# A change to a kernel

A Trainium2 kernel in Tile for eight cores. Each change is traced through the code before it is run; then its result is given, and at the end why.

## The inputs

From the reference program:

~~~python
kernel_name = 'mk_early_fusion_d1_tok_img1024_r4_10bf60'
~~~

The reference program's inputs, by name, type and shape, before any split over the cores:

~~~text
x: bfloat16 [32, 256, 64, 2]
txt: bfloat16 [32, 77, 256]
L0_tok_log_dt: bfloat16 [256]
L0_tok_inv_A_real: bfloat16 [256, 64]
L0_tok_A_imag: bfloat16 [256, 64]
L0_tok_B_ri: bfloat16 [256, 64, 2]
L0_attn_w_attn: bfloat16 [256, 768]
L0_attn_b_attn: bfloat16 [768]
L0_attn_w_proj: bfloat16 [256, 256]
L0_attn_b_proj: bfloat16 [256]
L0_ffn_ln_g: bfloat16 [256]
L0_ffn_ln_b: bfloat16 [256]
L0_ffn_bn_g: bfloat16 [256]
L0_ffn_bn_b: bfloat16 [256]
L0_ffn_bn_mean: bfloat16 [256]
L0_ffn_bn_var: bfloat16 [256]
L0_ffn_Wr: bfloat16 [256, 8]
L0_ffn_br: bfloat16 [8]
L0_ffn_W_down: bfloat16 [8, 256, 64]
L0_ffn_b_down: bfloat16 [8, 64]
L0_ffn_W_up: bfloat16 [8, 64, 256]
L0_ffn_b_up: bfloat16 [8, 256]
~~~

## The kernel

This version passes the check below.

~~~python
import math
from contextlib import ExitStack
import concourse.bass as bass
from concourse import mybir
from concourse.libnrt import PhysicalAddress
from concourse.replica_groups import get_dma_mask_from_physical, logical_to_physical_core_id
ALU = mybir.AluOpType
AF = mybir.ActivationFunctionType
F32 = mybir.dt.float32
BF = mybir.dt.bfloat16
U32 = mybir.dt.uint32
I32 = mybir.dt.int32
ET = mybir.EngineType
PSUM = bass.MemoryType.PSUM
MESH = ("core_a", "core_b", "hbm")
GROUPS = [list(range(8))]
S = 333
SP = 384
NB = 4
CH = [(0, 128), (128, 128), (256, 77)]
PW = 666
DMAX = 1e31
RMAX = 3e18
POFF = [0, 333, 538]
EPS = 1e-5
def input_shard_spec():
    return {
        "x": (None, MESH, None, None),
        "txt": (MESH, None, None),
        "L0_tok_log_dt": (MESH,),
        "L0_tok_inv_A_real": (MESH, None),
        "L0_tok_A_imag": (MESH, None),
        "L0_tok_B_ri": (MESH, None, None),
    }
def kernel(tc, ins, outs):
    nc = tc.nc
    V, G, A, T = nc.vector, nc.gpsimd, nc.scalar, nc.tensor
    out = outs[0]
    st = ExitStack()
    cp = st.enter_context(tc.tile_pool(name="const", bufs=1))
    wk = st.enter_context(tc.tile_pool(name="work", bufs=2))
    def ct(name, shape, dt=BF):
        return cp.tile(shape, dt, name=name)
    mm = T.matmul
    A.preload_act_table_set("natural_log_exp_and_others")
    eps1 = ct("eps1", [128, 1], F32)
    V.memset(eps1[:], EPS)
    eps2 = ct("eps2", [128, 1], F32)
    V.memset(eps2[:], EPS * EPS)
    l40 = ct("l40", [128, 1], F32)
    V.memset(l40[:], -40.0 * math.log(2.0))
    P0 = ct("P0", [32, 257])
    xn = ct("xn", [128, 8, 128])
    xv = ins["x"][:, :, :, :].rearrange("c h n r -> (c h) (n r)").rearrange("(t p) f -> p t f", p=128)
    nc.sync.dma_start(out=P0[:, 0:64], in_=ins["L0_tok_inv_A_real"][:, :])
    nc.scalar.dma_start(out=P0[:, 256:257], in_=ins["L0_tok_log_dt"][:].unsqueeze(1))
    nc.sync.dma_start(out=P0[:, 64:128], in_=ins["L0_tok_A_imag"][:, :])
    nc.scalar.dma_start(out=P0[:, 128:256], in_=ins["L0_tok_B_ri"][:, :, :].rearrange("h n r -> h (n r)"))
    nc.sync.dma_start(out=xn[:, 0:4, :], in_=xv[:, 0:4, :])
    nc.scalar.dma_start(out=xn[:, 4:8, :], in_=xv[:, 4:8, :])
    wa = ct("wa", [128, 2, 768])
    nc.sync.dma_start(out=wa[:], in_=ins["L0_attn_w_attn"][:, :].rearrange("(k p) c -> p k c", p=128))
    txn = ct("txn", [77, NB, 256])
    nc.sync.dma_start(out=txn[:], in_=ins["txt"][:, :, :].rearrange("c s d -> s c d"))
    wp = ct("wp", [128, 2, 256])
    nc.sync.dma_start(out=wp[:], in_=ins["L0_attn_w_proj"][:, :].rearrange("(k p) c -> p k c", p=128))
    wd = ct("wd", [128, 2, 8, 64])
    for k in range(2):
        nc.sync.dma_start(out=wd[:, k], in_=ins["L0_ffn_W_down"][:, k * 128 : (k + 1) * 128, :].rearrange("e p h -> p e h"))
    wu = ct("wu", [65, 8, 256])
    nc.sync.dma_start(out=wu[0:64], in_=ins["L0_ffn_W_up"][:, :, :].rearrange("e h d -> h e d"))
    idf = ct("idf", [128, 128], F32)
    G.memset(idf[:], 1.0)
    G.affine_select(idf[:], idf[:], pattern=[[1, 128]], compare_op=ALU.is_equal, fill=0.0, base=0, channel_multiplier=-1)
    idb = ct("idb", [128, 128])
    G.tensor_copy(idb[:], idf[:])
    vecs = ["L0_attn_b_proj", "L0_ffn_ln_g", "L0_ffn_ln_b", "L0_ffn_bn_g", "L0_ffn_bn_b", "L0_ffn_bn_mean", "L0_ffn_bn_var"]
    vrow = ct("vrow", [20, 128])
    for i, n in enumerate(vecs):
        nc.gpsimd.dma_start(out=vrow[2 * i : 2 * i + 2, :], in_=ins[n][:].rearrange("(k p) -> k p", p=128))
    nc.gpsimd.dma_start(out=vrow[14:20, :], in_=ins["L0_attn_b_attn"][:].rearrange("(k p) -> k p", p=128))
    bdr = ct("bdr", [8, 64])
    nc.gpsimd.dma_start(out=bdr[:], in_=ins["L0_ffn_b_down"][:, :])
    wr = ct("wr", [128, 2, 8])
    nc.gpsimd.dma_start(out=wr[:], in_=ins["L0_ffn_Wr"][:, :].rearrange("(k p) e -> p k e", p=128))
    brb = ct("brb", [128, 8])
    nc.gpsimd.dma_start(out=brb[:], in_=ins["L0_ffn_br"][:].unsqueeze(0).to_broadcast([128, 8]))
    nc.gpsimd.dma_start(out=wu[64:65], in_=ins["L0_ffn_b_up"][:, :].unsqueeze(0))
    o256 = ct("o256", [128, 128])
    G.memset(o256[:], 1.0 / 256)
    o256f = ct("o256f", [128, 128], F32)
    G.memset(o256f[:], 1.0 / 256)
    ones1 = ct("ones1", [128, 1])
    G.memset(ones1[:], 1.0 / 256)
    onesp = ct("onesp", [128, 2, 32])
    G.memset(onesp[:], 0.0)
    G.memset(onesp[:, 0, 0:16], 1.0)
    G.memset(onesp[:, 1, 16:32], 1.0)
    iota8 = ct("iota8", [128, 8], F32)
    G.iota(iota8[:], pattern=[[1, 8]], base=0, channel_multiplier=0, allow_small_or_imprecise_dtypes=True)
    msk = ct("msk", [128, 2], F32)
    mrow = ct("mrow", [128, 8, 16], F32)
    G.memset(mrow[:], 0.0)
    G.memset(mrow[:, 0:8:2, :], 1.0)
    hT = ct("hT", [128, 2, NB, SP])
    G.memset(hT[:, :, :, S:SP], 0.0)
    V1 = [ct(f"V1_{b}", [128, 3, 768]) for b in range(2)]
    for b in range(2):
        G.memset(V1[b][:], 0.0)
    PT = [ct(f"PT{i}", [128, 2, PW]) for i in range(6)]
    flg = ct("flg", [128, 3, 2 * NB], F32)
    bad = ct("bad", [128, 1], I32)
    xTs, kTs, h2s, hids = [], [], [], []
    for i in range(2):
        xTs.append(ct(f"xT{i}", [128, 2, SP]))
        G.memset(xTs[i][:, :, S:SP], 0.0)
        kTs.append(ct(f"kT{i}", [128, 2, 2, SP]))
        G.memset(kTs[i][:, :, :, S:SP], 0.0)
        h2s.append(ct(f"h2{i}", [128, 2, SP]))
        G.memset(h2s[i][:, :, S:SP], 0.0)
        hids.append(ct(f"hid{i}", [65, SP]))
        G.memset(hids[i][:, S:SP], 0.0)
    send = ct("send", [128, 8, 256])
    recv = ct("recv", [128, 8, 256])
    rgat = [ct(f"rgat{b}", [128, 8, 3, 256]) for b in range(NB)]
    ok = ct("ok", [128, 16], F32)
    G.memset(ok[:], 0.0)
    okall = ct("okall", [128, 8, 16], F32)
    idle = ct("idle", [128, 8, 16], F32)
    was = ct("was", [128, 2, 768])
    vT = ct("vT", [128, 20], F32)
    vTb = ct("vTb", [128, 20])
    bp2 = ct("bp2", [128, 2], F32)
    wds = ct("wds", [128, 2, 8, 65])
    bd2 = ct("bd2", [65, 8], F32)
    wrf = ct("wrf", [128, 2, 8], F32)
    brf = ct("brf", [128, 8], F32)
    def rsqrt(dst, v, n, tag, bias=None):
        t = wk.tile([128, n], F32, name="ln" + tag)
        if bias is None:
            A.activation(t[:], v, AF.Ln)
        else:
            A.activation(t[:], v, AF.Ln, bias=bias)
        A.activation(dst, t[:], AF.Exp, scale=-0.5)
    with tc.tile_pool(name="psA", bufs=1, space=PSUM) as pa, tc.tile_pool(name="wkA", bufs=1) as wa_pool:
        def at(name, shape, dt=F32):
            return wa_pool.tile(shape, dt, name=name)
        dt_ = at("dt_", [32, 1])
        A.activation(dt_[:], P0[:, 256:257], AF.Exp)
        eA = at("eA", [32, 64])
        A.activation(eA[:], P0[:, 0:64], AF.Exp)
        D = at("D", [32, 4, 64])
        m1 = at("m1", [32, 64])
        b2 = at("b2", [32, 64])
        t0 = at("t0", [32, 64])
        t1 = at("t1", [32, 64])
        V.tensor_scalar(b2[:], P0[:, 64:128], dt_[:], 0.5, op0=ALU.mult, op1=ALU.mult)
        V.tensor_tensor(t1[:], b2[:], b2[:], op=ALU.mult)
        V.tensor_scalar(m1[:], eA[:], dt_[:], 0.5, op0=ALU.mult, op1=ALU.mult)
        V.tensor_scalar(m1[:], m1[:], 1.0, None, op0=ALU.add)
        V.tensor_tensor(t0[:], m1[:], m1[:], op=ALU.mult)
        V.tensor_tensor(t0[:], t0[:], t1[:], op=ALU.add)
        V.reciprocal(t0[:], t0[:])
        V.scalar_tensor_tensor(D[:, 1], b2[:], -2.0, t0[:], op0=ALU.mult, op1=ALU.mult)
        V.tensor_tensor(t1[:], m1[:], t0[:], op=ALU.mult)
        V.tensor_scalar(D[:, 0], t1[:], 2.0, -1.0, op0=ALU.mult, op1=ALU.add)
        V.tensor_copy(D[:, 2:4], P0[:, 128:256].rearrange("p (n r) -> p r n", r=2))
        psD = pa.tile([128, 4, 16], F32, name="psD")
        for k in (2, 3, 0, 1):
            for hh in range(2):
                mm(psD[64 * hh : 64 * hh + 64, k, :], D[:, k, :], idf[0:32, 16 * hh : 16 * hh + 16], start=True, stop=True)
        X = at("X", [128, 3, 17, 16])
        V.memset(X[:, 1, 0, :], 1.0)
        V.memset(X[:, 0, 0, :], 0.0)
        V.memset(X[:, 2, 0, :], 0.0)
        V.tensor_copy(X[:, 1:3, 1, :], psD[:, 0:2, :])
        V.tensor_scalar(X[:, 0, 1, :], psD[:, 1, :], -1.0, None, op0=ALU.mult)
        BB = at("BB", [128, 2, 16])
        V.tensor_scalar(BB[:], psD[:, 2:4, :], 2.0, None, op0=ALU.mult)
        BL = at("BL", [128, 2, 2, 16], BF)
        V.tensor_copy(BL[:, 0], BB[:])
        u0 = at("u0", [128, 2, 16, 16])
        u1 = at("u1", [128, 2, 16, 16])
        def double(Z, base, m):
            a0, a1 = base, base + m
            r = Z[:, 1, a1 - 1, :].unsqueeze(1).unsqueeze(1).to_broadcast([128, 2, m, 16])
            i = Z[:, 2, a1 - 1, :].unsqueeze(1).unsqueeze(1).to_broadcast([128, 2, m, 16])
            V.tensor_tensor(u0[:, :, 0:m, :], Z[:, 1:3, a0:a1, :], r, op=ALU.mult)
            V.tensor_tensor(u1[:, :, 0:m, :], Z[:, 0:2, a0:a1, :], i, op=ALU.mult)
            V.tensor_tensor(Z[:, 1:3, a1 : a1 + m, :], u0[:, :, 0:m, :], u1[:, :, 0:m, :], op=ALU.add)
            V.tensor_scalar(Z[:, 0, a1 : a1 + m, :], Z[:, 2, a1 : a1 + m, :], -1.0, None, op0=ALU.mult)
        for m in (1, 2, 4, 8):
            double(X, 1, m)
        Q = at("Q", [128, 2, 3, 16, 8], BF)
        for g in range(2):
            A.activation(Q[:, g], X[:, :, 0:16, 8 * g : 8 * g + 8], AF.Copy)
        Y = at("Y", [128, 3, 8, 16])
        V.tensor_copy(Y[:, :, 0, :], X[:, :, 16, :])
        for m in (1, 2, 4):
            double(Y, 0, m)
        PB = at("PB", [128, 2, 2, 8, 8], BF)
        for g in range(2):
            V.tensor_copy(PB[:, g], Y[:, 1:3, :, 8 * g : 8 * g + 8])
        VT = [at(f"VT{g}", [128, 2, 8, 128], BF) for g in range(2)]
        tA = [at(f"tA{g}", [128, 7, 32, 8], BF) for g in range(2)]
        tB = [at(f"tB{g}", [128, 7, 32, 8], BF) for g in range(2)]
        def outer(E, g, a0, a1):
            n = a1 - a0
            q12 = Q[:, g, 1:3].rearrange("p r b h -> p (r b) h").unsqueeze(1).to_broadcast([128, n, 32, 8])
            q01 = Q[:, g, 0:2].rearrange("p r b h -> p (r b) h").unsqueeze(1).to_broadcast([128, n, 32, 8])
            pr = PB[:, g, 0, a0 - 1 : a1 - 1, :].unsqueeze(2).to_broadcast([128, n, 32, 8])
            pi = PB[:, g, 1, a0 - 1 : a1 - 1, :].unsqueeze(2).to_broadcast([128, n, 32, 8])
            sl = slice(a0 - 1, a1 - 1)
            E.tensor_tensor(tA[g][:, sl], q12, pr, op=ALU.mult)
            E.tensor_tensor(tB[g][:, sl], q01, pi, op=ALU.mult)
            tv = [t[:, sl].rearrange("p a (r b) h -> p a r (b h)", r=2) for t in (tA[g], tB[g])]
            E.tensor_tensor(VT[g][:, :, a0:a1].rearrange("p r a f -> p a r f"), tv[0], tv[1], op=ALU.add)
        psC = pa.tile([128, 2, 32, 16], F32, name="psC")
        for t in range(8):
            for ri in range(2):
                for hh in range(2):
                    lhs = xn[:, t, :].rearrange("p (n r) -> p r n", r=2)[:, ri, :]
                    rhs = idb[:].rearrange("p (c h) -> p c h", h=32)[:, :, 16 * hh : 16 * hh + 16]
                    mm(psC[64 * hh : 64 * hh + 64, ri, 4 * t : 4 * t + 4, :], lhs, rhs, start=True, stop=True)
        C3 = at("C3", [128, 3, 32, 16], BF)
        A.activation(C3[:, 1:3], psC[:], AF.Copy)
        A.activation(C3[:, 0], psC[:, 1], AF.Copy, scale=-1.0)
        GG = at("GG", [128, 2, 64, 16], BF)
        gA = at("gA", [128, 2, 64, 16], BF)
        gB = at("gB", [128, 2, 64, 16], BF)
        def gmul(E, lt, hs):
            n = hs.stop - hs.start
            br_ = BL[:, lt, 0, hs].unsqueeze(1).to_broadcast([128, 64, n])
            bi_ = BL[:, lt, 1, hs].unsqueeze(1).to_broadcast([128, 64, n])
            E.tensor_tensor(gA[:, lt, :, hs], C3[:, 1:3].rearrange("p r c h -> p (r c) h")[:, :, hs], br_, op=ALU.mult)
            E.tensor_tensor(gB[:, lt, :, hs], C3[:, 0:2].rearrange("p r c h -> p (r c) h")[:, :, hs], bi_, op=ALU.mult)
            E.tensor_tensor(GG[:, lt, :, hs], gA[:, lt, :, hs], gB[:, lt, :, hs], op=ALU.add)
        gmul(G, 0, slice(0, 16))
        w0 = at("w0", [128, 2, 16])
        w1 = at("w1", [128, 2, 16])
        V.tensor_tensor(w0[:], BB[:], Y[:, 1, 7, :].unsqueeze(1).to_broadcast([128, 2, 16]), op=ALU.mult)
        V.tensor_tensor(w1[:], BB[:], Y[:, 2, 7, :].unsqueeze(1).to_broadcast([128, 2, 16]), op=ALU.mult)
        V.tensor_tensor(BL[:, 1, 0], w0[:, 0], w1[:, 1], op=ALU.add)
        V.tensor_tensor(BL[:, 1, 1], w0[:, 1], w1[:, 0], op=ALU.subtract)
        for g in range(2):
            A.activation(VT[g][:, :, 0], Q[:, g, 1:3].rearrange("p r b h -> p r (b h)"), AF.Copy)
        outer(V, 0, 1, 8)
        gmul(V, 1, slice(0, 8))
        outer(G, 1, 6, 8)
        outer(V, 1, 1, 6)
        gmul(V, 1, slice(8, 16))
        psK = [[pa.tile([128, 8, 2, 32], F32, name=f"psK{g}{hh}") for hh in range(2)] for g in range(2)]
        for g in range(2):
            for h in range(8):
                for ri in range(2):
                    for hh in range(2):
                        ps = slice(64 * hh, 64 * hh + 64)
                        mm(
                            psK[g][hh][:, h],
                            VT[g][ps, ri].rearrange("p a (b h) -> p h (a b)", h=8)[:, h],
                            GG[ps, :, 32 * ri : 32 * ri + 32, 8 * g + h],
                            start=(ri == 0),
                            stop=(ri == 1),
                        )
            for hh in range(2):
                o = send[:].rearrange("p s f -> p (s f)").rearrange("p (dc l h) -> p dc l h", l=2, h=32)
                o = o[:, :, :, 16 * hh + 8 * g : 16 * hh + 8 * g + 8]
                i = psK[g][hh][:].rearrange("p h l c -> p c l h")
                if hh == 0:
                    A.activation(o, i, AF.Copy)
                else:
                    V.tensor_copy(o, i)
    cc = st.enter_context(tc.collective(replica_groups=GROUPS, shared_outs=[recv[:], okall[:], idle[:]] + [r[:] for r in rgat], sems=3 + 2 * NB))
    inc = cc.remote_dma_broadcast_einops(recv[:], send[:], remote_sem=cc.sems[0], rearrange="R p S f -> S p R f")
    cc.wait_inc(cc.sems[0], inc, acquire=[recv[:]])
    with tc.tile_pool(name="psP", bufs=1, space=PSUM) as pp, tc.tile_pool(name="wkP", bufs=1) as wkp:
        psX = pp.tile([128, 2, NB, 78], BF, name="psX")
        for b in range(NB):
            for k in range(2):
                T.transpose(psX[:, k, b, 0:77], txn[:, b, 128 * k : 128 * k + 128], idb[0:77, 0:77])
        A.activation(hT[:, :, :, 256:S], psX[:, :, :, 0:77], AF.Copy)
        psv = pp.tile([128, 32], F32, name="psv", tag="sm", bufs=2)
        mm(psv[:, 0:20], vrow[:], idb[0:20, 0:20], start=True, stop=True)
        V.tensor_copy(vT[:], psv[:, 0:20])
        V.tensor_copy(vTb[:], vT[:])
        psm = pp.tile([128, 1], F32, name="psm", tag="sm", bufs=2)
        mm(psm[:], mrow[:].rearrange("p a b -> p (a b)"), o256f[:, 0:1], start=True, stop=True)
        V.tensor_scalar(msk[:, 0:1], psm[:], 2.0, None, op0=ALU.mult)
        V.tensor_scalar(msk[:, 1:2], msk[:, 0:1], -1.0, 1.0, op0=ALU.mult, op1=ALU.add)
        psw = pp.tile([128, 2, 512], F32, name="psw")
        for n in range(2):
            for k in range(2):
                mm(psw[:, n, 0:384], o256[:], wa[:, k, 384 * n : 384 * n + 384], start=(k == 0), stop=(k == 1))
        for k in range(2):
            V.tensor_tensor(
                was[:, k].rearrange("p (n c) -> p n c", n=2), wa[:, k].rearrange("p (n c) -> p n c", n=2), psw[:, :, 0:384], op=ALU.subtract
            )
        psb = pp.tile([128, 2], F32, name="psb", tag="sm", bufs=2)
        for m in range(2):
            for k in range(2):
                mm(psb[:, m : m + 1], wp[:, k, 128 * m : 128 * m + 128], vTb[:, 18 + k : 19 + k], start=(k == 0), stop=(k == 1))
        V.tensor_tensor(bp2[:], psb[:], vT[:, 0:2], op=ALU.add)
        gw = wkp.tile([128, 2, 512], BF, name="gw")
        for k in range(2):
            V.tensor_scalar(gw[:, k], wd[:, k].rearrange("p e h -> p (e h)"), vT[:, 2 + k : 3 + k], None, op0=ALU.mult)
        psd = pp.tile([128, 512], F32, name="psd")
        for k in range(2):
            mm(psd[:], o256[:], gw[:, k], start=(k == 0), stop=(k == 1))
        G.memset(wds[:, :, :, 64:65], 0.0)
        for k in range(2):
            V.tensor_tensor(
                wds[:, k, :, 0:64], gw[:, k].rearrange("p (e h) -> p e h", h=64), psd[:].rearrange("p (e h) -> p e h", h=64), op=ALU.subtract
            )
        psbd = pp.tile([64, 8], F32, name="psbd", tag="sm", bufs=2)
        mm(psbd[:], bdr[:], idb[0:8, 0:8], start=True, stop=False, skip_group_check=True)
        for e in range(8):
            for k in range(2):
                mm(psbd[:, e : e + 1], wd[:, k, e, :], vTb[:, 4 + k : 5 + k], start=False, stop=(e == 7 and k == 1), skip_group_check=True)
        V.memset(bd2[64:65, :], 1.0)
        V.tensor_copy(bd2[0:64, :], psbd[:])
        bns = wkp.tile([128, 2], F32, name="bns")
        V.tensor_scalar(bns[:], vT[:, 12:14], EPS, None, op0=ALU.add)
        rsqrt(bns[:], bns[:], 2, "bn")
        V.tensor_tensor(bns[:], bns[:], vT[:, 6:8], op=ALU.mult)
        cv = wkp.tile([128, 2], F32, name="cv")
        V.tensor_tensor(cv[:], vT[:, 4:6], vT[:, 10:12], op=ALU.subtract)
        V.tensor_tensor(cv[:], cv[:], bns[:], op=ALU.mult)
        V.tensor_tensor(cv[:], cv[:], vT[:, 8:10], op=ALU.add)
        gbn = wkp.tile([128, 2], F32, name="gbn")
        V.tensor_tensor(gbn[:], bns[:], vT[:, 2:4], op=ALU.mult)
        wr32 = wkp.tile([128, 2, 8], F32, name="wr32")
        V.tensor_copy(wr32[:], wr[:])
        gwr = wkp.tile([128, 2, 8], F32, name="gwr")
        for k in range(2):
            V.tensor_scalar(gwr[:, k], wr32[:, k], gbn[:, k : k + 1], None, op0=ALU.mult)
        psr = pp.tile([128, 16], F32, name="psr", tag="sm", bufs=2)
        for k in range(2):
            mm(psr[:, 0:8], o256f[:], gwr[:, k], start=(k == 0), stop=(k == 1))
        for k in range(2):
            V.tensor_tensor(wrf[:, k], gwr[:, k], psr[:, 0:8], op=ALU.subtract)
        V.tensor_scalar(wrf[:], wrf[:], 1.0 / S, None, op0=ALU.mult)
        psr2 = pp.tile([128, 8], F32, name="psr2", tag="sm", bufs=2)
        for k in range(2):
            mm(psr2[:], cv[:, k : k + 1].to_broadcast([128, 128]), wr32[:, k], start=(k == 0), stop=(k == 1))
        V.tensor_tensor(brf[:], psr2[:], brb[:], op=ALU.add)
    sc = st.enter_context(tc.tile_pool(name="sc", bufs=2, space=PSUM))
    pv = st.enter_context(tc.tile_pool(name="pv", bufs=1, space=PSUM))
    mp = st.enter_context(tc.tile_pool(name="mp", bufs=2, space=PSUM))
    def mtile(shape, dt=F32):
        return mp.tile(shape, dt, name="mt", tag="mt")
    def square(src, tag, eng=V):
        sq = wk.tile([128, 2, SP], BF, name="sq" + tag)
        eng.tensor_tensor(sq[:], src, src, op=ALU.mult)
        return sq
    def stats(pairs, tag, second):
        nb = len(pairs)
        n = 3 * nb
        ps = mtile([128, 2, n])
        for i, (t, q) in enumerate(pairs):
            for j in range(3):
                for w, x in ((0, t), (1, q)):
                    for k in range(2):
                        mm(ps[:, w, 3 * i + j : 3 * i + j + 1], x[:, k, 128 * j : 128 * j + 128], ones1[:], start=(k == 0), stop=(k == 1))
        sm = wk.tile([128, 2, n], F32, name="sm" + tag)
        V.tensor_copy(sm[:], ps[:])
        v = wk.tile([128, n], F32, name="va" + tag)
        V.tensor_tensor(v[:], sm[:, 0], sm[:, 0], op=ALU.mult)
        V.tensor_tensor(v[:], sm[:, 1], v[:], op=ALU.subtract)
        rb = wk.tile([128, n], BF, name="rb" + tag)
        if second:
            V.tensor_scalar(v[:], v[:], 0.0, 1.0 + EPS, op0=ALU.max, op1=ALU.mult)
            rsqrt(rb[:], v[:], n, tag, bias=eps2[:])
        else:
            V.tensor_scalar(v[:], v[:], 0.0, None, op0=ALU.max)
            rsqrt(rb[:], v[:], n, tag, bias=eps1[:])
        return rb
    def spread(rb, i):
        R = mtile([128, S])
        for j, (s0, w) in enumerate(CH):
            mm(R[:, s0 : s0 + w], rb[:, 3 * i + j : 3 * i + j + 1].to_broadcast([128, 128]), idb[:, 0:w], start=True, stop=True)
        return R
    def unpack(b):
        V.tensor_copy(
            hT[:, :, b, 0:256].rearrange("p l (r h) -> p l r h", h=32),
            recv[:].rearrange("p r (c l h) -> p c l r h", c=NB, l=2)[:, b],
        )
    qTs = {}
    rbs = {}
    def stats_rest():
        sqs = []
        for b in range(1, NB):
            sqs.append((hT[:, :, b, :], square(hT[:, :, b, :], str(b), G)[:]))
            yield 1
        yield 2
        rb = stats(sqs, "r", False)
        yield 4
        for b in range(1, NB):
            rbs[b] = (rb, b - 1)
    def pre(b):
        h = hT[:, :, b, :]
        xT, kT, v1 = xTs[b % 2], kTs[b % 2], V1[b % 2]
        R = spread(*rbs[b])
        V.tensor_tensor(xT[:, :, 0:S], h[:, :, 0:S], R[:].unsqueeze(1).to_broadcast([128, 2, S]), op=ALU.mult)
        qT = wk.tile([128, 2, S], BF, name="qT")
        kf = wk.tile([128, 2, S], BF, name="kf")
        qTs[b] = qT
        yield 3
        for m in (0, 2, 1, 3):
            ps = mtile([128, S])
            for k in range(2):
                mm(ps[:], was[:, k, 128 * m : 128 * m + 128], xT[:, k, 0:S], start=(k == 0), stop=(k == 1))
            bias = vT[:, 14 + m : 15 + m]
            if m < 2:
                V.tensor_scalar(qT[:, m], ps[:], bias, None, op0=ALU.add)
            else:
                V.tensor_scalar(kf[:, m - 2], ps[:], bias, None, op0=ALU.add)
                for par in range(2):
                    V.tensor_scalar(kT[:, m - 2, par, 0:S], kf[:, m - 2], msk[:, par : par + 1], None, op0=ALU.mult)
            yield 1
        for j in range(3):
            ps = mtile([128, 256])
            for k in range(2):
                mm(ps[:], xT[:, k, 128 * j : 128 * j + 128], was[:, k, 512:768], start=(k == 0), stop=(k == 1))
            V.tensor_copy(
                v1[:, j].rearrange("p (g t c) -> p g t c", t=2, c=48)[:, :, :, 0:16],
                ps[:].rearrange("p (g t d) -> p g t d", t=2, d=16),
            )
            yield 1
    def pt(b, u):
        return PT[(8 * b + u) % 6]
    def operands(b, u):
        half = u // 4
        qT, kT = qTs[b], kTs[b % 2]
        hp = (0, 4, 1, 5)[u % 4]
        ops = []
        for hd in (hp, hp + 2):
            rs = slice(32 * (hd // 2), 32 * (hd // 2) + 32)
            ops.append((kT[rs, half, hd % 2, :], qT[rs, half, :], (32 * (hd // 2), 0)))
        return ops
    sss = {}
    def scores(t):
        b, u, part = t // 16, t % 16 // 2, t % 2
        ops = operands(b, u)
        ss = sss[t] = sc.tile([128, 2, 512], F32, name="ss", tag="sc")
        if part == 0:
            for i, (kk, qq, tp) in enumerate(ops):
                mm(ss[:, i, 0:S], kk[:, 0:128], qq, start=True, stop=True, tile_position=tp)
            return
        for i, (kk, qq, tp) in enumerate(ops):
            mm(ss[:, i, 0:205], kk[:, 128:256], qq[:, 128:S], start=True, stop=True, tile_position=tp)
        for i, (kk, qq, tp) in enumerate(ops):
            mm(ss[:, i, 205:282], kk[:, 256:384], qq[:, 256:S], start=True, stop=True, tile_position=tp)
    def exps(t):
        b, u, part = t // 16, t % 16 // 2, t % 2
        P, ss = pt(b, u), sss.pop(t)
        if part == 0:
            A.activation(P[:, :, 0:S], ss[:, :, 0:S], AF.Exp, scale=0.25)
            return
        A.activation(P[:, :, S : S + 282], ss[:, :, 0:282], AF.Exp, scale=0.25)
        blk = P[:].rearrange("p i (c w) -> p i c w", c=2)[:, :, :, 0:128]
        G.affine_select(blk, blk, pattern=[[0, 2], [0, 2], [1, 128]], compare_op=ALU.is_ge, fill=0.0, base=0, channel_multiplier=-1)
        blk = P[0:77, :, 538:615]
        G.affine_select(blk, blk, pattern=[[0, 2], [1, 77]], compare_op=ALU.is_ge, fill=0.0, base=0, channel_multiplier=-1)
    pvs = {}
    order = [0]
    aTs = {}
    def weigh(b, half, par, chunks):
        v1 = V1[b % 2]
        for c in chunks:
            s0, w = CH[c]
            for nd in "ND":
                for g in range(4):
                    P = pt(b, 4 * half + 2 * par + g // 2)[0:w, g % 2, POFF[c] : POFF[c] + S - s0]
                    o = 96 * (4 * half + g) + 32 * par
                    mm(
                        pvs[nd][32 * g : 32 * g + 32, s0:S],
                        v1[0:w, c, o : o + 32] if nd == "N" else onesp[0:w, par],
                        P,
                        start=(par == 0 and c == 0),
                        stop=(par == 1 and c == 2),
                        tile_position=(0, 32 * g),
                        skip_group_check=True,
                    )
    def close(b, half, par):
        yield 3
        i = 2 * b + half
        while order[0] < 2 * i + par:
            yield 1
        if par == 0:
            pvs["N"] = pv.tile([128, S], F32, name="pvN")
            pvs["D"] = pv.tile([128, S], F32, name="pvD")
        weigh(b, half, par, (0,))
        yield 1
        weigh(b, half, par, (1, 2))
        if par == 0:
            order[0] += 1
            return
        if half == 0:
            aTs[b] = wk.tile([128, 2, S], BF, name="aT")
        ln_ = wk.tile([128, S], F32, name="lnD")
        V.tensor_scalar(ln_[:], pvs["D"][:], DMAX, None, op0=ALU.min, op1=ALU.max, accum_out=flg[:, 0, i : i + 1])
        yield 2
        A.activation(ln_[:], ln_[:], AF.Ln, scale=2.0**-40)
        rec = wk.tile([128, S], F32, name="rec")
        A.activation(rec[:], ln_[:], AF.Exp, scale=-1.0, bias=l40[:], accum_out=flg[:, 1, i : i + 1])
        yield 2
        V.scalar_tensor_tensor(
            aTs[b][:, half], pvs["N"][:], 1.0, rec[:], op0=ALU.mult, op1=ALU.mult, accum_out=flg[:, 2, i : i + 1]
        )
        order[0] += 1
        if half == 1:
            add(finish(b), 1)
            if b == NB - 1:
                add(share_flags(), 2)
    def share_flags():
        yield 3
        good = wk.tile([128, 3, 2 * NB], F32, name="good")
        V.tensor_tensor(good[:, 2], flg[:, 2], flg[:, 2], op=ALU.mult)
        V.tensor_scalar(good[:, 0], flg[:, 0], 0.9 * DMAX, None, op0=ALU.is_lt)
        V.tensor_scalar(good[:, 1], flg[:, 1], RMAX, None, op0=ALU.is_lt)
        V.tensor_scalar(good[:, 2], good[:, 2], 1e37, None, op0=ALU.is_lt)
        gsum = wk.tile([128, 1], F32, name="gsum")
        V.tensor_reduce(gsum[:], good[:], axis=mybir.AxisListType.XY, op=ALU.add)
        yield 3
        ps = mtile([128, 1])
        mm(ps[:], o256f[:], gsum[:], start=True, stop=True)
        V.tensor_copy(ok[:, 0:1], ps[:])
        inc = cc.remote_dma_broadcast_einops(okall[:], ok[:], remote_sem=cc.sems[1 + 2 * NB], repeat="R p f -> S p R f")
        cc.wait_inc(cc.sems[1 + 2 * NB], inc, acquire=[okall[:]])
        yield 8
        tot = wk.tile([128, 1], F32, name="tot")
        V.tensor_reduce(tot[:], okall[:].rearrange("p r f -> p (r f)"), axis=mybir.AxisListType.X, op=ALU.add)
        V.tensor_scalar(bad[:], tot[:], 8.0 * 6 * NB * 128 / 256 - 0.25, None, op0=ALU.is_lt)
    def attend(b):
        qT, kT, v1 = qTs[b], kTs[b % 2], V1[b % 2]
        aT = aTs[b] = wk.tile([128, 2, S], BF, name="aT")
        for half in range(2):
            pn = pv.tile([128, S], F32, name="pvN")
            for hd in range(8):
                g, par = hd // 2, hd % 2
                rs = slice(32 * g, 32 * g + 32)
                for j, (s0, w) in enumerate(CH):
                    ps = mtile([128, S])
                    mm(ps[0:w, :], qT[rs, half, s0 : s0 + w], kT[rs, half, par, 0:S], start=True, stop=True, tile_position=(32 * g, 0))
                    sx = wk.tile([128, S], F32, name="lnD")
                    V.tensor_copy(sx[0:w], ps[0:w])
                    G.affine_select(sx[0:w], sx[0:w], pattern=[[-1, S]], compare_op=ALU.is_ge, fill=-40000.0, base=s0, channel_multiplier=1)
                    mx = wk.tile([128, 1], F32, name="nm")
                    V.tensor_reduce(mx[0:w], sx[0:w], axis=mybir.AxisListType.X, op=ALU.max)
                    V.tensor_scalar(mx[0:w], mx[0:w], -0.25, None, op0=ALU.mult)
                    den = wk.tile([128, 1], F32, name="gs")
                    pr = wk.tile([128, S], F32, name="rec")
                    A.activation(pr[0:w], sx[0:w], AF.Exp, scale=0.25, bias=mx[0:w], accum_out=den[0:w])
                    V.reciprocal(den[0:w], den[0:w])
                    pb = wk.tile([128, 2, S], BF, name="kf")
                    V.tensor_scalar(pb[0:w, 0], pr[0:w], den[0:w], None, op0=ALU.mult)
                    for c, (t0_, kw) in enumerate(CH):
                        pt_ = mtile([128, 128], BF)
                        T.transpose(pt_[0:kw, 0:w], pb[0:w, 0, t0_ : t0_ + kw], idb[0:w, 0:w])
                        V.tensor_copy(PT[c][0:kw, 0, s0 : s0 + w], pt_[0:kw, 0:w])
                for c, (_, kw) in enumerate(CH):
                    o = 96 * (4 * half + g) + 32 * par
                    mm(
                        pn[32 * g : 32 * g + 32, :],
                        v1[0:kw, c, o : o + 32],
                        PT[c][0:kw, 0, 0:S],
                        start=(par == 0 and c == 0),
                        stop=(par == 1 and c == 2),
                        tile_position=(0, 32 * g),
                        skip_group_check=True,
                    )
            V.tensor_copy(aT[:, half], pn[:])
    def finish(b):
        yield 3
        yield from ffn(b, rgat)
        yield 2
        gather(b, rgat, 1)
    def ffn(b, bufs):
        h, h2, hid, aT = hT[:, :, b, :], h2s[b % 2], hids[b % 2], aTs[b]
        for m in range(2):
            ps = mtile([128, S])
            for k in range(2):
                mm(ps[:], wp[:, k, 128 * m : 128 * m + 128], aT[:, k, :], start=(k == 0), stop=(k == 1))
            V.scalar_tensor_tensor(h2[:, m, 0:S], ps[:], bp2[:, m : m + 1], h[:, m, 0:S], op0=ALU.add, op1=ALU.add)
            yield 1
        sq = square(h2[:], "2")
        yield 2
        rb = stats([(h2[:], sq[:])], "2", True)
        yield 5
        R2 = spread(rb, 0)
        hr = wk.tile([128, 2, S], BF, name="hr")
        xs = wk.tile([128, 2], F32, name="xs")
        for k in range(2):
            V.scalar_tensor_tensor(hr[:, k], h2[:, k, 0:S], 1.0, R2[:], op0=ALU.mult, op1=ALU.mult, accum_out=xs[:, k : k + 1])
        yield 3
        psl = mtile([128, 8])
        for k in range(2):
            mm(psl[:], xs[:, k : k + 1].to_broadcast([128, 128]), wrf[:, k], start=(k == 0), stop=(k == 1))
        lg = wk.tile([128, 8], F32, name="lg")
        V.tensor_tensor(lg[:], psl[:], brf[:], op=ALU.add)
        mx = wk.tile([128, 8], F32, name="mx")
        ix = wk.tile([128, 8], U32, name="ix")
        V.max(mx[:], lg[:])
        V.max_index(ix[:], mx[:], lg[:])
        nm = wk.tile([128, 1], F32, name="nm")
        V.tensor_scalar(nm[:], mx[:, 0:1], -1.0, None, op0=ALU.mult)
        ixf = wk.tile([128, 1], F32, name="ixf")
        V.tensor_copy(ixf[:], ix[:, 0:1])
        yield 2
        ex = wk.tile([128, 8], F32, name="ex")
        gs = wk.tile([128, 1], F32, name="gs")
        A.activation(ex[:], lg[:], AF.Exp, bias=nm[:], accum_out=gs[:])
        yield 1
        gate = wk.tile([128, 1], F32, name="gate")
        V.reciprocal(gate[:], gs[:])
        oh = wk.tile([65, 8], F32, name="oh")
        V.tensor_scalar(oh[:], iota8[0:65, :], ixf[0:65, :], gate[0:65, :], op0=ALU.is_equal, op1=ALU.mult)
        gb = wk.tile([65, 1], F32, name="gb")
        ohx = wk.tile([65, 8], F32, name="ohx")
        V.scalar_tensor_tensor(ohx[:], oh[:], 1.0, bd2[:], op0=ALU.mult, op1=ALU.mult, accum_out=gb[:])
        e_ = nc.values_load(ix[0:1, 0:1], engines=[ET.PE], min_val=0, max_val=7)
        psh = mtile([65, S])
        wdf = wds[:].rearrange("p k e h -> p k (e h)")
        for k in range(2):
            mm(psh[:], wdf[:, k, bass.ds(e_ * 65, 65)], hr[:, k, :], start=(k == 0), stop=(k == 1))
        yield 1
        A.activation(hid[:, 0:S], psh[:], AF.Relu, bias=gb[:], scale=gate[0:65, :])
        yield 2
        wuf = wu[:].rearrange("p e d -> p (e d)")
        for j in range(3):
            pso = mtile([128, 256])
            js = slice(128 * j, 128 * j + 128)
            for k in range(2):
                mm(pso[:, 128 * k : 128 * k + 128], h2[:, k, js], idb[:], start=(k == 0), stop=False, skip_group_check=True)
            mm(pso[:], hid[:, js], wuf[:, bass.ds(e_ * 256, 256)], start=False, stop=True, skip_group_check=True)
            if j == 1:
                A.copy(bufs[b][:, 0, j], pso[:])
            else:
                V.tensor_copy(bufs[b][:, 0, j], pso[:])
            yield 1
    def gather(b, bufs, first):
        sem = cc.sems[first + b]
        g = bufs[b]
        for arm in tc.SwitchCoreId([ET.Pool, ET.SP]):
            rank = arm.logical % 8
            base = arm.logical - rank
            tgt = logical_to_physical_core_id(base, arm.node_id_4)
            tp = PhysicalAddress.from_phys(tgt, node_id=arm.node_id_4)
            if rank != 0:
                mask = get_dma_mask_from_physical(arm.pa.phys, tgt)
                cc.remote_dma(
                    g[:, rank].rearrange("p j d -> p (j d)"),
                    g[:, 0].rearrange("p j d -> p (j d)"),
                    remote_sem=sem,
                    pid=tp.pnc,
                    routing_id=tp.rid,
                    dma_engine_mask=mask,
                )
            else:
                tot = 0
                for r in range(1, 8):
                    src = logical_to_physical_core_id(base + r, arm.node_id_4)
                    tot += bin(get_dma_mask_from_physical(src, tgt)).count("1")
                cc.wait_inc(sem, tot, acquire=[g[:, 1:8]])
                ov = out[:, :, :].rearrange("(r c) s d -> c s r d", c=NB)[b]
                for j, (s0, w) in enumerate(CH):
                    nc.sync.dma_start(out=ov[s0 : s0 + w], in_=g[0:w, :, j, :])
    for b in range(NB):
        unpack(b)
    slot = 0
    fill = []
    def add(g, prio=0):
        fill.append([slot + next(g), g, prio])
    def step(g):
        d = next(g[1], None)
        if d is None:
            fill.remove(g)
        else:
            g[0] = slot + d
    def advance(limit=99):
        for g in sorted(fill, key=lambda g: g[2]):
            if g[0] <= slot and limit:
                step(g)
                limit -= 1
    def pre_next(b):
        while b not in rbs:
            yield 1
        yield from pre(b)
    nxt = [None] * (NB + 1)
    with tc.manual_schedule(engines={ET.PE, ET.Activation, ET.DVE}):
        warm = pv.tile([128, 512], F32, name="pvN")
        def busy(n):
            for _ in range(n):
                mm(warm[:], o256[:], wa[:, 0, 0:512], start=True, stop=True)
        busy(8)
        rbs[0] = (stats([(hT[:, :, 0, :], square(hT[:, :, 0, :], "0")[:])], "0", False), 0)
        nxt[0] = [0, pre(0), -1]
        fill.append(nxt[0])
        busy(4)
        for n in (2, 1, 0):
            step(nxt[0])
            busy(n)
        add(stats_rest(), 2)
        scores(0)
        scores(1)
        for v in range(8 * NB):
            b, u = v // 8, v % 8
            if u == 7 and b + 1 < NB:
                while nxt[b + 1] in fill:
                    step(nxt[b + 1])
            exps(2 * v)
            exps(2 * v + 1)
            if v + 1 < 8 * NB:
                scores(2 * v + 2)
                scores(2 * v + 3)
            if u % 2 == 1:
                add(close(b, u // 4, (u % 4) // 2))
            if u == 1 and b + 1 < NB:
                nxt[b + 1] = [slot, pre_next(b + 1), 2]
                fill.append(nxt[b + 1])
            advance(2)
            slot += 1
            advance(2)
            slot += 1
        while fill:
            advance()
            slot += 1
    redo = nc.values_load(bad[0:1, 0:1], min_val=0, max_val=1)
    with tc.If(redo != 0):
        for b in range(NB):
            for j in range(3):
                V.memset(rgat[b][0:1, 1, j, 0:1], 0.0)
                V.tensor_copy(ok[0:1, 1 + 3 * b + j : 2 + 3 * b + j], rgat[b][0:1, 1, j, 0:1])
        inc = cc.remote_dma_broadcast_einops(idle[:], ok[:], remote_sem=cc.sems[2 + 2 * NB], repeat="R p f -> S p R f")
        cc.wait_inc(cc.sems[2 + 2 * NB], inc, acquire=[idle[:]])
        zero = wk.tile([1, 1], F32, name="zero")
        V.tensor_scalar(zero[:], idle[0:1, 7, 1:2], 0.0, None, op0=ALU.mult)
        f0 = stats([(hT[:, :, 0, :], square(hT[:, :, 0, :], "0")[:])], "0", False)
        f1 = stats([(hT[:, :, b, :], square(hT[:, :, b, :], str(b))[:]) for b in range(1, NB)], "r", False)
        for b in range(NB):
            rbs[b] = (f1, b - 1) if b else (f0, 0)
            for _ in pre(b):
                pass
            attend(b)
            for _ in ffn(b, rgat):
                pass
            V.tensor_tensor(rgat[b][0:1, 0, 0, 0:1], rgat[b][0:1, 0, 0, 0:1], zero[:], op=ALU.add)
            gather(b, rgat, 1 + NB)
    st.close()
~~~

## The check

Each version is built for the chip and then run in the instruction-level simulator with its race detector on. The run must end, and the outputs must be finite and agree with the reference within bounds. A version can fail by a data race, a semaphore race, a deadlock, NaN or inf, wrong values, a read of memory that it has not written, or a refusal by the build. The simulator fills memory that was never written with NaN and refuses most reads of bytes that still belong to an earlier tile. Tile gives a tile its slot at its first write; tiles of one tag take their slots in the order in which the code first writes them, while other ready work may be reordered; a deadlock over slots is found when the kernel is built.

## Change 1, to the kernel above

~~~diff
--- before.py
+++ after.py
@@ -1,4 +1,3 @@
-import math
 from contextlib import ExitStack
 import concourse.bass as bass
 from concourse import mybir
@@ -19,8 +18,9 @@
 NB = 4
 CH = [(0, 128), (128, 128), (256, 77)]
 PW = 666
-DMAX = 1e31
-RMAX = 3e18
+DMAX = 1e19
+RMAX = 1e30
+SHIFT = -12.0
 POFF = [0, 333, 538]
 EPS = 1e-5
 def input_shard_spec():
@@ -47,8 +47,8 @@
     V.memset(eps1[:], EPS)
     eps2 = ct("eps2", [128, 1], F32)
     V.memset(eps2[:], EPS * EPS)
-    l40 = ct("l40", [128, 1], F32)
-    V.memset(l40[:], -40.0 * math.log(2.0))
+    shift = ct("shift", [128, 1], F32)
+    V.memset(shift[:], SHIFT)
     P0 = ct("P0", [32, 257])
     xn = ct("xn", [128, 8, 128])
     xv = ins["x"][:, :, :, :].rearrange("c h n r -> (c h) (n r)").rearrange("(t p) f -> p t f", p=128)
@@ -454,9 +454,9 @@
         b, u, part = t // 16, t % 16 // 2, t % 2
         P, ss = pt(b, u), sss.pop(t)
         if part == 0:
-            A.activation(P[:, :, 0:S], ss[:, :, 0:S], AF.Exp, scale=0.25)
+            A.activation(P[:, :, 0:S], ss[:, :, 0:S], AF.Exp, scale=0.25, bias=shift[:])
             return
-        A.activation(P[:, :, S : S + 282], ss[:, :, 0:282], AF.Exp, scale=0.25)
+        A.activation(P[:, :, S : S + 282], ss[:, :, 0:282], AF.Exp, scale=0.25, bias=shift[:])
         blk = P[:].rearrange("p i (c w) -> p i c w", c=2)[:, :, :, 0:128]
         G.affine_select(blk, blk, pattern=[[0, 2], [0, 2], [1, 128]], compare_op=ALU.is_ge, fill=0.0, base=0, channel_multiplier=-1)
         blk = P[0:77, :, 538:615]
@@ -500,9 +500,9 @@
         ln_ = wk.tile([128, S], F32, name="lnD")
         V.tensor_scalar(ln_[:], pvs["D"][:], DMAX, None, op0=ALU.min, op1=ALU.max, accum_out=flg[:, 0, i : i + 1])
         yield 2
-        A.activation(ln_[:], ln_[:], AF.Ln, scale=2.0**-40)
+        A.activation(ln_[:], ln_[:], AF.Ln)
         rec = wk.tile([128, S], F32, name="rec")
-        A.activation(rec[:], ln_[:], AF.Exp, scale=-1.0, bias=l40[:], accum_out=flg[:, 1, i : i + 1])
+        A.activation(rec[:], ln_[:], AF.Exp, scale=-1.0, accum_out=flg[:, 1, i : i + 1])
         yield 2
         V.scalar_tensor_tensor(
             aTs[b][:, half], pvs["N"][:], 1.0, rec[:], op0=ALU.mult, op1=ALU.mult, accum_out=flg[:, 2, i : i + 1]
~~~

### Trace

1. The diff, hunk by hunk.
- `import math` is removed.
- `DMAX` goes from 1e31 to 1e19, `RMAX` from 3e18 to 1e30, and `SHIFT = -12.0` is new.
- The const tile `l40` [128,1] F32 is replaced by `shift` [128,1] F32, filled by `V.memset(shift[:], SHIFT)`.
- Both `Exp` activations in `exps` gain `bias=shift[:]`. They read the `sc` PSUM tiles and write `PT[i]`.
- In `close`, the `Ln` loses `scale=2.0**-40` and the `Exp` loses `bias=l40[:]`. They touch `ln_`, `rec` and `flg[:, 1, i]`.
Apart from that const tile, no tag, semaphore, PSUM bank, slot or loop bound is altered.

2. Names. Is anything left that uses a removed name? `math` occurred only in `math.log(2.0)`, in the removed memset. `l40` was allocated, memset and read once in `close`; all three places are in the diff. `SHIFT` is a module constant, and `shift` is a local of `kernel`, visible to the nested `exps`. Nothing in the printed body rebinds `shift`.

3. Space. `cp` loses one [128,1] F32 tile and gains one of the same shape, so the total for the const pool is unchanged.

4. Legality of the bias. The Trainium skill states that ACTIVATE computes func(scale*in + bias) and that the bias may be a [128,1] per-partition operand, with SBUF or PSUM data. Here the input is `ss[:, :, 0:S]`, 128 partitions by 2 by 333 in PSUM; the output is bf16 in SBUF; `shift[:]` covers all 128 partitions in F32. The second call has 128 by 2 by 282. Mixing an immediate scale with a pointer bias is already the form of the softmax `Exp` on `ex`, with `bias=nm[:]`.

5. Order of the write and the reads. `V.memset(shift[:], SHIFT)` is at the top on DVE; the first read is `exps(0)` on ACT inside `tc.manual_schedule`. Different engines need a semaphore, and Tile derives one from the access to the tile. The memset is traced long before, ahead of DVE work that `exps(0)` depends on anyway: `scores(0)` needs `qT` and `kT`, which DVE writes. No later write to `shift` exists, so there is no write-after-read either.

6. Does the shift cancel? In `weigh`, the N pass multiplies `v1` by `P` and the D pass multiplies `onesp` by the same `P`. Each valid entry is exp(0.25 s − 12), so N and D both carry the factor e^−12, about 6.1e-6. The result is `pvs["N"] * rec` with rec = exp(−ln D) = 1/D. The factor drops out.
All parts of a row carry it: chunk 0 comes from part 0 (columns 0 to 332), chunk 1 from part 1 (columns 333 to 537), chunk 2 from columns 538 to 614. Both calls were given the bias, so no row mixes shifted and unshifted terms.

7. Removal of the old pair. Before, `Ln` took D·2^−40 and gave ln D − 40 ln 2; the `Exp` formed −(ln D − 40 ln 2) − 40 ln 2 = −ln D. Now `Ln` gives ln D and `Exp` with `scale=-1.0` gives 1/D. Both halves of the correction left together, so no 2^40 factor remains.

8. Masked entries. `G.affine_select` fills with 0.0 after the exponential, so masked entries stay zero whatever the bias. For part 1 the block view is c=0 columns 0 to 127 and c=1 columns 333 to 460, then 538 to 614. These columns are untouched by the diff. Row 0 keeps exactly its diagonal term, so D there is exp(x−12) with x = 0.25 s, which is nonzero for ordinary x.

9. Range of `Ln`. Does losing the scale move its input out of a safe range? The clamp before was 1e31, and 1e31 / 1.0995e12 = 9.1e18. The clamp is now 1e19, almost the same upper input. At the lower end, old rec < 3e18 meant D above 3.3e-19, or 3e-31 after scaling; new rec < 1e30 means D above 1e-30. So the accepted interval at the `Ln` input is nearly the same as before. The Trainium skill does not give Ln's valid range. For x near 0, D runs from about 6e-6 (row 0) to 333·6e-6 = 2e-3, well inside, and rec is at most about 1.6e5.

10. Flags. For `flg[:, 0]`, the maximum of min(D, 1e19) must be below 9e18; D near 2e-3 passes. For `flg[:, 1]`, the sum of 333 values of at most about 1.6e5 is near 5e7, below 1e30. `flg[:, 2]` sums normalised outputs, which are unchanged in size; its square stays below 1e37. The threshold in `share_flags` is 8·6·4·128/256 − 0.25 = 95.75 against a full 96, and it counts flags, so the new constants do not alter it.

11. Which scores leave the fast path? A single-term D below 9e18 (ln 43.6) needs x under about 55.6; 1/D below 1e30 (ln 69) needs x above about −57. Before, the interval was about −42 to 71. Would a score of 60 then come out wrong? It fails flags in `flg[:, 0]`; only if more than 64 flags fail is `bad` raised, and then the `tc.If(redo != 0)` path recomputes through `attend`, which uses its own row maximum and neither `shift` nor `l40`. A huge D is clamped by min before `Ln`. The scores of the drawn inputs are not printed; attention on normalised rows gives no ground for values near 55.

12. Precision. 0.25 s − 12 is one fused fp32 step; rounding near 12 is about 5e-7 in the exponent, far under bf16's rounding of `P`. `P` near 6e-6 is a normal bf16 number. `Ln` now returns magnitudes of 6 to 12 rather than about 22 to 28, so the exp of it loses less.

13. Tables and timing. `Exp` and `Ln` are both in `natural_log_exp_and_others`, preloaded at the top; no new function appears. A pointer bias adds some 93 ns per `exps` call and removes as much from the `rec` exp. The order on PE, ACT and DVE is as written, with no instruction added or moved inside the schedule, so slot order for `ss`, `pvN`, `pvD`, `lnD` and `rec` is the same.

14. Weighing. No fault was found. The riskiest new access is the read of `shift` by every `Exp` in `exps`, closed by its memset on all 128 partitions and Tile's tracking. The riskiest arithmetic is the shift itself, closed by N and D sharing one `P`. A remaining doubt is the unseen score range, covered by the fallback only when more than 64 flags fail. The forecast is a pass.

Verdict before the run: it passes the check (chance of passing: 94 in 100).

### Result

The version passed the check.

## Why change 1 passed

A near version produced NaN or inf:

~~~text
concourse.bass_interp.WorkerFailure: Worker process crashed during simulation: 1 (exit code 1), 2 (exit code 1), 3 (exit code 1), 4 (exit code 1), 5 (exit code 1), 6 (exit code 1), 7 (exit code 1), 8 (exit code 1)
Worker 1 raised bass_rust.NonfiniteError: dt.float32@ss_614_set:[[1024, 128], [512, 2], [1, 333]]_acted has 5718 nonfinite elements, 6.707488738738738%
(The other workers' errors are in this exception's `raised`, and on stderr.)
~~~

From that version to this one:

~~~diff
--- before.py
+++ after.py
@@ -1,3 +1,2 @@
-import math
 from contextlib import ExitStack
 import concourse.bass as bass
@@ -20,6 +19,7 @@
 CH = [(0, 128), (128, 128), (256, 77)]
 PW = 666
-DMAX = 1e31
-RMAX = 3e18
+DMAX = 1e19
+RMAX = 1e30
+SHIFT = -12.0
 POFF = [0, 333, 538]
 EPS = 1e-5
@@ -48,6 +48,6 @@
     eps2 = ct("eps2", [128, 1], F32)
     V.memset(eps2[:], EPS * EPS)
-    l40 = ct("l40", [128, 1], F32)
-    V.memset(l40[:], -40.0 * math.log(2.0))
+    shift = ct("shift", [128, 1], F32)
+    V.memset(shift[:], SHIFT)
     P0 = ct("P0", [32, 257])
     xn = ct("xn", [128, 8, 128])
@@ -455,7 +455,7 @@
         P, ss = pt(b, u), sss.pop(t)
         if part == 0:
-            A.activation(P[:, :, 0:S], ss[:, :, 0:S], AF.Exp, scale=2.0)
+            A.activation(P[:, :, 0:S], ss[:, :, 0:S], AF.Exp, scale=0.25, bias=shift[:])
             return
-        A.activation(P[:, :, S : S + 282], ss[:, :, 0:282], AF.Exp, scale=2.0)
+        A.activation(P[:, :, S : S + 282], ss[:, :, 0:282], AF.Exp, scale=0.25, bias=shift[:])
         blk = P[:].rearrange("p i (c w) -> p i c w", c=2)[:, :, :, 0:128]
         G.affine_select(blk, blk, pattern=[[0, 2], [0, 2], [1, 128]], compare_op=ALU.is_ge, fill=0.0, base=0, channel_multiplier=-1)
@@ -501,7 +501,7 @@
         V.tensor_scalar(ln_[:], pvs["D"][:], DMAX, None, op0=ALU.min, op1=ALU.max, accum_out=flg[:, 0, i : i + 1])
         yield 2
-        A.activation(ln_[:], ln_[:], AF.Ln, scale=2.0**-40)
+        A.activation(ln_[:], ln_[:], AF.Ln)
         rec = wk.tile([128, S], F32, name="rec")
-        A.activation(rec[:], ln_[:], AF.Exp, scale=-1.0, bias=l40[:], accum_out=flg[:, 1, i : i + 1])
+        A.activation(rec[:], ln_[:], AF.Exp, scale=-1.0, accum_out=flg[:, 1, i : i + 1])
         yield 2
         V.scalar_tensor_tensor(
~~~

The change could most easily have broken in `exps`, where `AF.Exp` turns raw scores in `ss` into bf16 weights in `P`. An exponent that is too large gives inf there, before any clamp or flag is reached. The line that keeps it right is `A.activation(P[:, :, 0:S], ss[:, :, 0:S], AF.Exp, scale=0.25, bias=shift[:])` with its part-1 twin: scale 0.25 and a shift of −12 applied to every entry. The shift then cancels, because `weigh` feeds the same `P` to the N and D matmuls and `rec` is exp(−ln D).

The near version wrote `scale=2.0` in those two calls, with no bias. Its message names an activated access on `ss_614` of 128 by 2 by 333, which is the part-0 shape, with 5718 nonfinite elements of 85248 (6.707 per cent). With a factor of 2, fp32 exp overflows once a raw score exceeds about 44.4 (88.7/2). At 0.25 with −12 it would need about 403. The `DMAX` clamp on `pvs["D"]` and the `tc.If(redo != 0)` path come later and could not stop that. The other differing lines, `DMAX`, `RMAX`, the `Ln` scale and `l40`, act only after D is summed, and the near version has them as in the kernel at the top, which passes. That kernel also passes at 0.25 with no bias, so the scale alone makes the fault, and the shift of −12 is not needed to avoid it.

On a chip. No chip run of this version is shown, and a pass in the simulator leaves that open.

The trace in hindsight. The forecast was right. Step 6 decided it, with step 7: N and D share one shifted `P`, and both halves of the 2^40 correction leave together. Step 9 is right about the limits but leaves one thing out: "almost the same upper input" is 9.1e18 against 1e19, and the accepted interval ends at 0.9·`DMAX`, which is 8.2e18 before and 9e18 now, still near. The arithmetic of steps 8 to 11 recounts correctly: 333·6.1e-6 is 2.0e-3, 1/6.1e-6 is 1.6e5, the flag total is 96. The sizes of D, `rec`, `P` and the `Ln` result in steps 9, 10 and 12 are a weak point, because they assume x near 0. The near run shows entries with x above about 11, and one such unmasked entry alone adds about 0.4 or more to D, far above 2e-3. Step 11 guessed at the scores; the near run shows that some raw scores exceed about 44, so 0.25 s above about 11. That is only a lower bound: it does not show how near to 55 the largest comes. The pass settles the doubt about Ln's range for the drawn inputs on this simulator only. Whether the redo arm ran is not printed.

To carry over. When a softmax exponent's scale or constant shift changes, check the largest exponent before the first clamp, and that numerator and denominator carry the same factor through to the reciprocal.
